# A change to a kernel

A Trainium2 kernel in raw Bass. Each change is traced through the code before it is run; then its result is given, and at the end why.

## The inputs

From the reference program:

~~~python
kernel_name = 'mk_vit_tower_postln_d2_tok_img768_r4_b79022'
~~~

The reference program's inputs, by name, type and shape:

~~~text
x: float32 [32, 3, 96, 96]
L0_tok_W: float32 [768, 192]
L0_tok_b: float32 [192]
L0_tok_positions: float32 [1, 192, 14, 14]
L0_tok_cls_embedding: float32 [1, 1, 192]
L0_attn_qkv_w: float32 [576, 192]
L0_attn_qkv_b: float32 [576]
L0_attn_ln_g: float32 [192]
L0_attn_ln_b: float32 [192]
L0_ffn_ln1_w: float32 [192]
L0_ffn_ln2_w: float32 [192]
L0_ffn_c_attn_w: float32 [576, 192]
L0_ffn_c_proj_w: float32 [192, 192]
L0_ffn_w_g: float32 [8, 192]
L0_ffn_c_fc: float32 [8, 192, 768]
L0_ffn_c_proj_e: float32 [8, 768, 192]
L1_attn_scale: float32 [12]
L1_attn_w_qkv: float32 [576, 192]
L1_attn_w_proj: float32 [192, 192]
L1_attn_b_proj: float32 [192]
L1_ffn_attn_q: float32 [4, 192, 768]
L1_ffn_attn_k: float32 [4, 192, 768]
L1_ffn_attn_v: float32 [4, 192, 768]
L1_ffn_attn_o: float32 [4, 768, 192]
L1_ffn_ffn_wi: float32 [4, 192, 768]
L1_ffn_ffn_wo: float32 [4, 768, 192]
L1_ffn_ln1: float32 [4, 192]
L1_ffn_ln2: float32 [4, 192]
L1_ffn_ln_f: float32 [192]
L1_ffn_rel_emb: float32 [32, 12]
L1_ffn_gate_w: float32 [2, 192, 8]
L1_ffn_moe_w1: float32 [2, 8, 192, 768]
L1_ffn_moe_w2: float32 [2, 8, 768, 192]
~~~

## The kernel

This version passes the check below. Parts that the changes do not touch are left out, as marked.

~~~python
from contextlib import ExitStack
import numpy as np
import concourse.bass as bass
from concourse import mybir
ALU = mybir.AluOpType
ACT = mybir.ActivationFunctionType
AX = mybir.AxisListType
F32 = mybir.dt.float32
F32R = mybir.dt.float32r
BF16 = mybir.dt.bfloat16
I32 = mybir.dt.int32
U32 = mybir.dt.uint32
B, CIN, IMGSZ, PATCH = 32, 3, 96, 16
GRID = IMGSZ // PATCH
NTOK = GRID * GRID + 1
C = 192
KC = C // 2
H = 12
IPG = 3
TG = IPG * NTOK
G = -(-B // IPG)
T = G * TG
T_REAL = B * NTOK
PD = CIN * PATCH * PATCH
PCH = PD // 128
F = 768
FC = F // 128
E = 8
TOP_K = 2
CAP = TOP_K * T_REAL // E
CAP += CAP % 2
LAYERS = 4
MOE_LAYERS = (1, 3)
NEG = -1.0e30
LN_EPS, RMS_EPS = 1e-5, 1e-6
SMALL_D = C // H
T5_D = 64
BLOCKS = [(0, 3), (3, 3), (6, 3), (9, 2)]
NB = len(BLOCKS)
BLOCK_OF = [b for b, (g0, n) in enumerate(BLOCKS) for _ in range(n)]
TP = TG + TG % 2
CX = 2 * 128
TL = 112
RSQRT_SEED = 1597463007.0
NEIGH, CAUSAL, DIAG, T5 = 0, 1, 2, 3
NATT = 3 + LAYERS
class Att:
# ... lines 48 to 61 left out
    def heads(self, u):
        if self.t5:
            return [(3 * (u // 2) + c, 64 * (u % 2)) for c in range(3)]
        return [(c, 32 * u) for c in range(3)]
    def head(self, chunk, start):
        return chunk * self.per_chunk + start // self.rows
ATTS = [Att(a) for a in range(NATT)]
def stages():
    out = [("att", 0), ("att", 1), ("ffn", 0), ("att", 2)]
    for l in range(LAYERS):
        out += [("att", T5 + l), ("ffn", 1 + l)]
    return out
SPARSE = (0, 2, 4)
GAT_RING = 4
HALVES = [(0, 6), (6, G)]
class Dispatch:
    def __init__(self, f):
        self.rows = 100 if f == 0 else 112
        self.parts = 3 if f == 0 else 2
        self.width = self.rows * self.parts
        self.per_expert = 1 if f == 0 else -(-T // self.width)
        self.tiles = E if f == 0 else (TOP_K * T + E * (self.width - 1)) // self.width
        self.units = E * self.per_expert + (0 if f == 0 else self.tiles - -(-TOP_K * T // self.width))
        self.stride = self.per_expert * self.width
DISPATCH = {f: Dispatch(f) for f in SPARSE}
class Blk:
    def __init__(self, load, groups=None, tile=None):
        self.load, self.groups, self.tile = load, groups, tile
def ffn_loads(f):
    if f == 0:
        return [("run", e) for e in range(E)]
    dense = ("run", E + (f - 1) + E * sum(1 for m in MOE_LAYERS if m < f - 1))
    if f in SPARSE:
        return [dense] + [("tile", k) for k in range(DISPATCH[f].tiles)] + [dense]
    return [dense]
LOADS, LOAD0 = [], {}
NRUNS = E + LAYERS + E * len(MOE_LAYERS)
_at = NRUNS
for _st in stages():
    LOAD0[_st] = len(LOADS)
    if _st[0] == "ffn":
        LOADS += [(_st, *_src) for _src in ffn_loads(_st[1])]
# ... lines 104 to 107 left out
NLOADS = len(LOADS)
NWEIGHTS = _at
DOWN = [r for r, load in enumerate(LOADS) if load[0][0] == "ffn"]
def ffn_blocks(f):
    r = LOAD0[("ffn", f)]
    dense = [(g0, n) for g0, n in BLOCKS]
    if f == 0:
        return [Blk(r + k, tile=k) for k in range(DISPATCH[f].tiles)]
    if f in SPARSE:
        n = DISPATCH[f].tiles
        return [Blk(r, groups=b) for b in dense[:2]] + [Blk(r + 1 + k, tile=k) for k in range(n)] \
            + [Blk(r + 1 + n, groups=b) for b in dense[2:]]
    return [Blk(r, groups=b) for b in dense]
FFN = {f: ffn_blocks(f) for f in range(LAYERS + 1)}
def qkv(a, g):
    return [(kind, g, j) for kind in ("Q", "K", "V") for j in range(ATTS[a].items)]
def first_block(a):
    s = ATTS[a]
    return [("QK", 0, j) for j in range(s.qk)] + [("V", 0, j) for j in range(s.vparts)]
def neigh_order():
# ... lines 128 to 130 left out
    for n in range(units + 3):
        g, u = divmod(n, 4)
        if u == 0:
# ... lines 134 to 144 left out
            if g == G:
                fill += [("next", x) for x in first_block(CAUSAL)]
            count, given, gap = len(fill), 0, 0
        if n == 8:
            out.append(("LATE",))
        if n in (24, 32):
            out.append(("W1", LOAD0[("att", CAUSAL)] + (n == 32)))
        steps = []
        if n < units:
# ... lines 154 to 174 left out
COMB_AT = {0: ((3, 0), (4, 2)), 1: ((5, 1), (6, 5)), 2: ((7, 3),), 3: ((8, 1),), 4: ((9, 1),), 5: ((10, 1),)}
def att_fill(a, g, last_stage, follower):
# ... lines 177 to 201 left out
    if last_stage in COMBINED and g < G:
        for c, k in COMB_AT.get(g, ()):
            slots[k].append(("prev", ("COMB", c)))
            if c + GAT_RING < G:
                slots[k].append(("prev", ("GAT", c + GAT_RING)))
    if a == DIAG and g >= 3:
        slots[4].append(("N2", g - 3))
    if ffn_next and 3 <= g < G:
# ... lines 210 to 217 left out
    if not ffn_next and g == G:
        slots[3] += [("next", x) for x in first_block(follower[1])]
    r = LOAD0[follower]
    if a == DIAG:
        slots[5] += {2: [("W1", r)], 9: [("W1", r + 1)], 10: [("W1", r + 2)]}.get(g, [])
    elif g == (2 if a == CAUSAL else 9):
        slots[5].append(("W1", r))
    if s.t5 and 1 <= g:
        slots[5].append(("OT", g - 1, 0))
    return slots
def att_order(a, last_stage, follower):
# ... lines 229 to 249 left out
    out += [("OT", G - 1, last), ("Y", G - 1)]
    if a == DIAG:
        out += [("N2", g) for g in range(G) if ("N2", g) not in out]
    return out
COMBINED = [("ffn", _f) for _f in SPARSE]
def dense_order(f):
    out = []
    before = []
    turns = [("A", g) for g in range(G - 3, G)]
    for b in range(NB):
        for m in range(FC):
# ... lines 261 to 267 left out
            if m == 2 and b < 2 and f < LAYERS:
                out.append(("W1", LOAD0[("att", T5 + f)] + b))
        out += before
        before = [("D", b, j) for j in range(BLOCKS[b][1])]
    if f < LAYERS:
        out.append(("W1", LOAD0[("att", T5 + f)] + 2))
    return out + before
def capacity_order():
# ... lines 276 to 278 left out
    for k in range(E):
        for m in range(FC):
            out.append(("U", k, m))
            if m == 2 and k + 1 < E:
                out += [("X", k + 1), ("W1", LOAD0[("ffn", 0)] + k + 1)]
            if k == E - 1 and m in (2, 4):
                out.append(("W1", LOAD0[("att", DIAG)] + m // 4))
            if m % 2 and k:
                out.append(("D", k - 1, m // 2))
# ... lines 288 to 291 left out
def routed_order(f, last):
# ... lines 293 to 295 left out
    n = DISPATCH[f].tiles
    r = LOAD0[("ffn", f)]
    out = []
    for b in range(2):
        for m in range(FC):
            out.append(("U", b, m))
            out += gates.get((b, m), [])
            if b and m % 2:
                out.append(("D", 0, m // 2))
    out += [("W1", r + 1), ("D", 1, 0), ("D", 1, 1), ("X", 0), ("D", 1, 2)]
    for k in range(n + 1):
        for m in range(FC):
            out.append(("U", 2 + k, m))
            if m == 2 and k + 1 < n:
                out.append(("X", k + 1))
            if m == 2 and (k < n or not last):
                out.append(("W1", r + k + 2))
            if k and m in (2, 5):
                out.append(("D", 1 + k, m // 3))
    out += [("GAT", 0), ("GAT", 1), ("GAT", 2), ("GAT", 3)]
    for m in range(FC):
        out.append(("U", 3 + n, m))
        if m % 2:
            out.append(("D", 2 + n, m // 2))
        if m >= (1 if last else 2) and (last or m < 5):
            g = m - (1 if last else 2)
            out += [("COMB", g), ("GAT", g + 4)]
        if m == 2 and not last:
            out.append(("W1", r + n + 3))
    out += [] if last else [("W1", r + n + 4), ("next", ("A", 0))]
    out.append(("D", 3 + n, 0))
    out += [] if last else [("next", ("A", 1))]
    out.append(("D", 3 + n, 1))
    out += [] if last else [("next", ("A", 2))]
    if last:
        for g in range(5, G):
            out.append(("COMB", g))
            out += [("GAT", g + 4)] if g + 4 < G else []
            if g == 5:
                out.append(("ROOT", 0))
            elif g < G - 1:
                out.append(("ADD", g - 6))
        out += [("ADD", 4), ("ADD", 5), ("ROOT", 1)]
        for g in range(6, G):
            out += [("ADD", g)]
            if g == 6:
                out.append(("ROOT", 2))
            if g > 6:
                out += [("FIN", g - 7)]
        out += [("ROOT", 3), ("FIN", 4), ("FIN", 5)] + [("FIN", g) for g in range(6, G)]
    return out
def ffn_order(f, last):
    if f == 0:
        return capacity_order()
    return routed_order(f, last) if f in SPARSE else dense_order(f)
def program():
    every = stages()
    out = []
    for i, st in enumerate(every):
        follower = every[i + 1] if i + 1 < len(every) else None
        if st == ("att", NEIGH):
            steps = neigh_order()
        else:
            steps = att_order(st[1], every[i - 1], follower) if st[0] == "att" else ffn_order(st[1], follower is None)
        for x in steps:
            out.append((follower, x[1]) if x[0] == "next" else (every[i - 1], x[1]) if x[0] == "prev" else (st, x))
    return out
PROGRAM = program()
def numbered():
    proj, score, turned, ready, norms = {}, {}, {}, {}, {}
    every = stages()
    after = dict(zip(every, every[1:] + [None]))
    for st, step in PROGRAM:
        key = (st, *step)
        if step[0] in ("TOK", "Q", "K", "QK", "V", "OT", "Y", "U"):
            proj[key] = len(proj)
        elif step[0] == "S" and st[1] != NEIGH:
            for e in range(2):
                score[(*key, e)] = len(score)
        elif step[0] in ("S", "L", "CNT", "D"):
            score[key] = len(score)
        elif step[0] in ("A", "X"):
            turned[key] = len(turned)
        dense_end = step[0] == "D" and st[1] not in SPARSE
        if step[0] in ("TOK", "Y", "N2") or (step[0] == "COMB" and st != ("ffn", LAYERS)) or (st == ("att", NEIGH) and step[0] == "PV" and step[2] == 3) \
                or dense_end:
            g = FFN[st[1]][step[1]].groups[0] + step[2] if dense_end else step[1]
            norms[(st, step[0], g)] = len(norms)
            ready[(st if step[0] == "TOK" else after[st], g)] = len(norms) - 1
    return proj, score, turned, ready, norms
PROJ, SCORE, TURNED, READY, NORMS = numbered()
SPLIT = [key for key in TURNED if key[0] != ("att", NEIGH)]
def att_load(a, step):
    r = LOAD0[("att", a)]
    if step[0] == "V":
        return r + (2 if ATTS[a].t5 else 1)
    return r + (step[2] // ATTS[a].chunks if ATTS[a].t5 else 0)
LAST_PROJ = {}
for _st, _step in PROGRAM:
    if _step[0] == "U":
        LAST_PROJ[FFN[_st[1]][_step[1]].load] = PROJ[(_st, *_step)]
    elif _step[0] in ("QK", "V") and _st[1] != NEIGH:
        LAST_PROJ[att_load(_st[1], _step)] = PROJ[(_st, *_step)]
OUTS = [(_st[1], _step[1], _step[2]) for _st, _step in PROGRAM if _step[0] == "PV"
        and (_step[2] == 3 if _st[1] == NEIGH else _step[2] == 1 or ATTS[_st[1]].t5)]
OUT_AT = {key: n for n, key in enumerate(OUTS)}
LAST_D = {}
for _st, _step in PROGRAM:
    if _step[0] == "D":
        LAST_D[FFN[_st[1]][_step[1]].load] = SCORE[(_st, *_step)]
LAST_X = {}
for _st, _step in PROGRAM:
    if _step[0] == "X":
        LAST_X[(_st[1], _step[1])] = TURNED[(_st, *_step)]
STORES = [(_st[1], FFN[_st[1]][_step[1]].tile) for _st, _step in PROGRAM
          if _step[0] == "D" and FFN[_st[1]][_step[1]].tile is not None
          and _step[2] == DISPATCH[_st[1]].parts - 1]
TOKENS_IN = [(_st[1], _step[1]) for _st, _step in PROGRAM if _step[0] == "X"]
SCATTERS = [(_st[1], _step[1]) for _st, _step in PROGRAM if _step[0] == "CNT"]
GATHERS = [(_st[1], _step[1]) for _st, _step in PROGRAM if _step[0] == "GAT"]
FIN_AT = {_step[1]: _i for _i, _step in enumerate(_s for _, _s in PROGRAM if _s[0] == "FIN")}
TABLE_F = [_f for _f in SPARSE if _f]
NORM_RING = 6
FW_RING = 2
PATCH_RING = 2
K_BEFORE, K_ONES, K_IOTA = [TG * i for i in range(3)]
Y_BAND, Y_BLOCK, Y_CAUSAL, Y_DIAG = [TG * i for i in range(4)]
Y_LNG, Y_LNB, Y_POS, Y_TOKB = [4 * TG + C * i for i in range(4)]
Y_WIDTH = 4 * TG + 4 * C
K_IDENT = 2 * TG + G * E
K_FULL = K_IDENT + TL
K_TRI = K_FULL + E * 6
K_STEP = K_TRI + E * E
NTILE = DISPATCH[2].tiles
K_TILE = K_STEP + NTILE * E
K_WIDTH = K_TILE + NTILE
FAR = 1 << 20
R_BPROJ, R_LNF = range(2)
GAIN = {("ffn", _f): _f for _f in range(LAYERS + 1)}
GAIN[("att", CAUSAL)] = LAYERS + 1
GAIN[("att", DIAG)] = LAYERS + 2
for _l in range(LAYERS):
    GAIN[("att", T5 + _l)] = LAYERS + 3 + _l
NGAIN = len(GAIN)
WG = {0: 0, 2: 1, 4: 2}
QK_SMALL = 4 * 32 * 3
AW_W = 4 * 2 * QK_SMALL + 2 * C
W_RING = 3
WO_W = FC * C
def tower(nc, patches, tok_w, consts, young, rows, gains, gates_w, head_scale, bias_src, edge,
          aw_neigh, wo_all, w1_all, w2_all, out, rows_in, rows_out):
    with ExitStack() as ctx:
        def sb(name, shape, dt=F32):
            return ctx.enter_context(nc.sbuf_tensor(name, shape, dt))
        def ps(name, shape):
            return ctx.enter_context(nc.psum_tensor(name, shape, F32))
        def sem(name):
            return ctx.enter_context(nc.semaphore(name))
        x = sb("x", [TG, G, C])
        held = sb("held", [TG, G, C])
        xn = sb("xn", [TL, G, CX])
        xa_hi = sb("xa_hi", [128, G, TP], F32R)
        xa_lo = sb("xa_lo", [128, G, TP], F32R)
        xb = sb("xb", [128, G, TP], F32R)
        tin = sb("tin", [TL, 2, 3, CX])
        tout = sb("tout", [TL, 2, 3, C])
        ta_hi = sb("ta_hi", [128, 2, 3 * 100], F32R)
        ta_lo = sb("ta_lo", [128, 2, 3 * 100], F32R)
        tb = sb("tb", [128, 2, 3 * 100], F32R)
        const = sb("const", [TL, K_WIDTH])
        row = sb("row", [TL, 2, C])
        gainf = sb("gainf", [128, 2, NGAIN])
        gatew = sb("gatew", [128, 2, 3, E])
        gate_hi = sb("gate_hi", [128, 2, 3, E], F32R)
        gate_lo = sb("gate_lo", [128, 2, 3, E], F32R)
        hscale = sb("hscale", [128, 3])
        identb = sb("identb", [TG, TG], BF16)
        maskb = sb("maskb", [TG, 3, 3, TG], BF16)
        relbias = sb("relbias", [TL, H, TG])
        wo = sb("wo", [128, WO_W])
        w1_in = sb("w1_in", [128, 2, F])
        w1_hi = sb("w1_hi", [128, W_RING, 2, F], F32R)
        w1_lo = sb("w1_lo", [128, W_RING, 2, F], F32R)
        w2 = sb("w2", [128, FW_RING, FC, C])
        v16 = sb("v16", [TG, 3, H, SMALL_D + 1])
        negmax = sb("negmax", [TG, 3])
        rden = sb("rden", [TG, H])
        stat = sb("stat", [TG, 6])
        mv = sb("mv", [TG, NORM_RING, 2])
        var = sb("var", [TG, NORM_RING])
        rs = sb("rs", [TG, NORM_RING])
        last_mv = sb("last_mv", [TG, G, 2])
        last_nr = sb("last_nr", [TG, 4, G])
        tmp = sb("tmp", [TG, 2])
        logit = sb("logit", [TG, G, E])
        best = sb("best", [TG, G, 8])
        best_at = sb("best_at", [TG, G, 8], U32)
        atf = sb("atf", [TG, G, 2])
        gap = sb("gap", [TG, G])
        egap = sb("egap", [TG, G])
        p1 = sb("p1", [TG, G])
        p2 = sb("p2", [TG, G])
        hot = sb("hot", [TG, G, 2, E])
        both = sb("both", [TG, 2, E])
        upto = sb("upto", [TG, E])
        rank = sb("rank", [TG, E])
        pick = sb("pick", [TG, 2, E])
        slot = sb("slot", [TG, G, 2])
        past = sb("past", [TG, 2])
        kept = sb("kept", [TG, G, 2])
        idx = sb("idx", [TL, G, 2], I32)
        t_n = sb("t_n", [1, E])
        t_tiles = sb("t_tiles", [1, E])
        t_ends = sb("t_ends", [1, E])
        t_wide = sb("t_wide", [1, NTILE, E])
        t_expert = sb("t_expert", [1, NTILE])
        t_unit = sb("t_unit", [1, NTILE])
        table = sb("table", [1, 2, NTILE], I32)
        with ExitStack() as neigh_only:
            def sn(name, shape):
                return neigh_only.enter_context(nc.sbuf_tensor(name, shape, F32))
            patch = sn("patch", [128, PATCH_RING, PCH, TG])
            tokw = sn("tokw", [128, PCH, C])
            aw_small = sn("aw_small", [KC + 1, AW_W])
            early = sn("early", [TL, Y_WIDTH])
            xband = sn("xband", [KC + 1, 2, 2, TG])
            xt = sn("xt", [KC + 1, 2, 2, TG])
            qt = sn("qt", [128, 2, 3, TG])
            kt = sn("kt", [128, 2, 3, TG])
            o_small = sn("o_small", [TG, 2, C])
        with ExitStack() as att_only:
            def sa(name, shape):
                return att_only.enter_context(nc.sbuf_tensor(name, shape, F32))
            qk = sa("qk", [128, 2, 12, 3 * TP])
            v64 = sa("v64", [TG, 3, H, T5_D + 1])
            prob = sa("prob", [TG, 4, 3, TG])
            probt = sa("probt", [TG, 4, 3, TG])
            o = sa("o", [TG, 2, F])
            ot = sa("ot", [128, 2, 6, TG])
        hid = sb("hid", [128, 2, FC, 3 * TP])
        ps_turn = ps("ps_turn", [128, 512])
        ps_proj = ps("ps_proj", [128, 2, 512])
        ps_score = ps("ps_score", [128, 2, 512])
        ps_pt = ps("ps_pt", [128, 512])
# ... lines 540 to 547 left out
        w1_rounded = sem("w1_rounded")
# ... lines 549 to 567 left out
        proj_full = sem("proj_full")
# ... lines 569 to 592 left out
        def young_row(at):
            return early[0:TG, at:at + C]
        def aw_part(at, n):
            return aw_small[:, at:at + 2 * n].rearrange("p (c n) -> p c n", c=2)
        def unit(a, g, u):
            return (a * G + g) * 4 + u
        NCONST, NLATE = 4, 5
        block = ctx.enter_context(nc.Block())
        @block.sync
        def _(sp):
            def load_const(dst, src, which):
                sp.dma_start(dst, src).then_inc(which, 16)
            def load_patch(g):
                if g >= PATCH_RING:
                    sp.wait_ge(proj_full, PROJ[(("att", 0), "TOK", g - PATCH_RING)] + 1)
                sp.dma_start(patch[:, g % PATCH_RING, :, :], patches[g]).then_inc(patch_in[g % PATCH_RING], 16)
            def load_wo(a):
                if a > CAUSAL:
                    sp.wait_ge(proj_full, PROJ[(("att", a - 1), "Y", G - 1)] + 1)
                sp.dma_start(wo[:], wo_all[a - CAUSAL]).then_inc(wo_in, 16)
            def load_w(r, second):
                source, at = LOADS[r][1:]
# ... lines 615 to 630 left out
            def next_load(r):
                if r < NLOADS and LOADS[r][1:] != ("tile", 0):
                    load_w(r, False)
            def next_down(r):
                n = DOWN.index(r) + FW_RING
                if n < len(DOWN) and LOADS[DOWN[n]][1:] != ("tile", 0):
                    load_w(DOWN[n], True)
            def tile_rows(where, f, k):
                d = DISPATCH[f]
                if f == 0:
                    return where[k]
                u = sp.value_load(table[0:1, 0, k:k + 1], min_val=0, max_val=d.units - 1)
                return where[bass.ds(u, 1), :, :].rearrange("o r n -> (o r) n")
            def load_rows(f, k):
                d = DISPATCH[f]
                n = TOKENS_IN.index((f, k))
                if k == 0:
                    sp.wait_ge(scattered, 32 * G * (SPARSE.index(f) + 1))
                if n >= 2:
                    sp.wait_ge(turn_full, LAST_X[TOKENS_IN[n - 2]] + 1)
                src = tile_rows(rows_in[f], f, k).rearrange("(s r) n -> r s n", r=d.rows)
                sp.dma_start(tin[0:d.rows, n % 2, 0:d.parts, :], src).then_inc(tin_in[n % 2], 16)
            def store_rows(st, step):
                f, (_, i, _) = st[1], step
                d = DISPATCH[f]
                k = FFN[f][i].tile
                n = STORES.index((f, k))
                for p in range(d.parts):
                    at = SCORE[(st, "D", i, p)]
                    sp.wait_ge(score_taken[at % 2], at // 2 + 1)
                dst = tile_rows(rows_out[f], f, k).rearrange("(s r) n -> r s n", r=d.rows)
                sp.dma_start(dst, tout[0:d.rows, n % 2, 0:d.parts, :]).then_inc(tout_out[n % 2], 16)
# ... lines 663 to 671 left out
            for dst, src in ((row[:], rows), (gainf[:], gains), (gatew[:], gates_w),
                             (hscale[:], head_scale), (relbias[:], bias_src)):
                load_const(dst, src, late_in)
            load_wo(CAUSAL)
            for g in range(PATCH_RING, G):
                load_patch(g)
            load_w(0, False)
            load_w(DOWN[0], True)
            load_w(DOWN[1], True)
            sp.wait_ge(spare_ready, 1)
            n = DISPATCH[0].units * DISPATCH[0].width // 96
# ... lines 683 to 690 left out
            for st, step in PROGRAM:
# ... lines 692 to 694 left out
                elif kind == "TAB":
                    sp.wait_ge(table_ready, TABLE_F.index(st[1]) + 1)
                    load_w(LOAD0[st] + 1, False)
                    load_w(LOAD0[st] + 1, True)
                    load_rows(st[1], 0)
                    load_rows(st[1], 1)
# ... lines 701 to 718 left out
        def _(pe):
            def proj_bank(key):
                n = PROJ[key]
                if n >= 2:
                    pe.wait_ge(proj_taken[n % 2], n // 2)
                return ps_proj[:, n % 2, :]
            def proj_out(key):
                n = PROJ[key]
                pe.wait_ge(proj_taken[n % 2], n // 2 + 1)
            def score_bank(key):
                n = SCORE[key]
                if n >= 2:
                    pe.wait_ge(score_taken[n % 2], n // 2)
                return ps_score[:, n % 2, :]
            def turn(st, g):
# ... lines 734 to 740 left out
                if st == ("att", NEIGH):
# ... lines 742 to 744 left out
                    for c in range(2):
                        last = pe.matmul(ps_turn[0:KC, (2 + c) * TG:(3 + c) * TG], src[:, g, c * KC:(c + 1) * KC],
                                         band, start=True, stop=True)
                elif st == ("att", DIAG):
                    pe.transpose(ps_turn[:, 0:TG], x[:, g, 0:128], ident)
                    for i in range(2):
                        last = pe.matmul(ps_turn[64 * i:64 * i + 64, TP:TP + TG], x[:, g, 128:C], ident, start=True,
                                         stop=True, skip_group_check=True)
                else:
                    for c in range(2):
                        last = pe.transpose(ps_turn[:, c * TP:c * TP + TG], xn[0:TG, g, c * 128:(c + 1) * 128], ident)
                last.then_inc(turn_full, 1)
            def turn_rows(st, k):
                d = DISPATCH[st[1]]
                n, at = TURNED[(st, "X", k)], TOKENS_IN.index((st[1], k))
                pe.wait_ge(xt_ready, n)
                pe.wait_ge(tin_in[at % 2], 16 * (at // 2 + 1))
                for p in range(d.parts):
                    for c, bank in enumerate((ps_turn, ps_pt)):
                        last = pe.transpose(bank[:, p * d.rows:(p + 1) * d.rows],
                                            tin[0:d.rows, at % 2, p, c * 128:(c + 1) * 128], tident[0:d.rows, 0:d.rows])
                last.then_inc(turn_full, 1)
            def neigh_step(st, step):
# ... lines 768 to 771 left out
                par = g % 2
                key = (st, *step)
                if kind == "A":
                    turn(st, g)
                elif kind == "TOK":
                    bank = proj_bank(key)
                    pe.wait_ge(patch_in[g % PATCH_RING], 16 * (g // PATCH_RING + 1))
                    for c in range(PCH):
                        last = pe.matmul(bank[0:TG, 0:C], patch[:, g % PATCH_RING, c, :], tokw[:, c, :],
                                         start=(c == 0), stop=(c == PCH - 1))
                    last.then_inc(proj_full, 1)
                elif kind in ("Q", "K"):
                    bank = proj_bank(key)
                    if step == ("Q", 0, 0):
                        pe.wait_ge(aw_in, 32)
                        pe.wait_ge(aw_scaled, 1)
                    pe.wait_ge(xt_ready, TURNED[(st, "A", g)] + 1)
                    which = 0 if kind == "Q" else 1
                    for i in range(3):
                        terms = []
                        for banded in range(2):
                            w = aw_part((2 * which + banded) * 2 * QK_SMALL, QK_SMALL)
                            for c in range(2):
                                k = KC + 1 if c == 0 else KC
                                src = xband[0:k, par, c, :] if banded else xt[0:k, par, c, :]
                                terms.append((w[0:k, c, i * 128:(i + 1) * 128], src))
                        for n, (w, src) in enumerate(terms):
                            last = pe.matmul(bank[:, i * TG:(i + 1) * TG], w, src, start=(n == 0),
                                             stop=(n == len(terms) - 1))
                    last.then_inc(proj_full, 1)
                elif kind == "V":
                    bank = proj_bank(key)
                    w = aw_part(8 * QK_SMALL, C)
                    for c in range(2):
                        k = KC + 1 if c == 0 else KC
                        last = pe.matmul(bank[0:TG, 0:C], xt[0:k, par, c, :], w[0:k, c, :], start=(c == 0),
                                         stop=(c == 1))
                    last.then_inc(proj_full, 1)
                elif kind == "S":
                    u = step[2]
                    bank = score_bank(key)
                    if u == 0:
                        for what in ("Q", "K", "V"):
                            proj_out((st, what, g, 0))
                    pe.matmul(bank[0:TG, 0:3 * TG], identb[:], maskb[:, NEIGH, :, :].rearrange("p h k -> p (h k)"),
                              start=True, stop=False, skip_group_check=True)
                    for i, (c, p) in enumerate(ATTS[NEIGH].heads(u)):
                        last = pe.matmul(bank[0:TG, i * TG:(i + 1) * TG], qt[p:p + 32, par, c, :],
                                         kt[p:p + 32, par, c, :], start=False, stop=True, skip_group_check=True)
                    last.then_inc(score_full, 1)
                elif kind == "PT":
                    turn_prob(NEIGH, g, step[2])
                elif kind == "PV":
                    u = step[2]
                    pe.wait_ge(pt_taken, unit(NEIGH, g, u) + 1)
                    if u == 0 and g:
                        pe.wait_ge(o_ready, g)
                    for i, (c, p) in enumerate(ATTS[NEIGH].heads(u)):
                        h = ATTS[NEIGH].head(c, p)
                        at = (h % 6) * (SMALL_D + 1)
                        last = pe.matmul(ps_o[0:TG, h // 6, at:at + SMALL_D + 1],
                                         probt[:, unit(NEIGH, g, u) % 4, i, :], v16[:, g % 3, h, :],
                                         start=True, stop=True, skip_group_check=True)
                    if u == 3:
                        last.then_inc(o_full, 1)
            def turn_prob(a, g, u):
                n = unit(a, g, u)
                pe.wait_ge(prob_ready, n + 1)
                if n:
                    pe.wait_ge(pt_taken, n)
                for i in range(3):
                    last = pe.transpose(ps_pt[0:TG, i * TG:(i + 1) * TG], prob[:, n % 4, i, :], ident)
                last.then_inc(pt_full, 1)
            def att_step(st, step):
                a = st[1]
                s = ATTS[a]
                kind, g = step[0], step[1]
                key = (st, *step)
                if kind == "A":
                    turn(st, g)
                elif kind == "QK":
                    _, b, j = step
                    g0, n = BLOCKS[b]
                    r = att_load(a, step)
                    slot = r % W_RING
                    bank = proj_bank(key)
                    if b == 0:
                        pe.wait_ge(w1_ready, r + 1)
                    if j == 0:
                        for x_g in range(g0, g0 + n):
                            pe.wait_ge(xt_ready, TURNED[(st, "A", x_g)] + 1)
                    at = (j % s.chunks if s.t5 else j) * 128
                    hi, lo, two = [t[:, g0:g0 + n, :].rearrange("p g t -> p (g t)") for t in (xa_hi, xa_lo, xb)]
                    terms = [(w1_hi, 0, hi), (w1_hi, 0, lo), (w1_lo, 0, hi), (w1_hi, 1, two), (w1_lo, 1, two)]
                    for i, (w, c, src) in enumerate(terms):
                        last = pe.matmul(bank[:, 0:n * TP], w[:, slot, c, at:at + 128], src, start=(i == 0),
                                         stop=(i == len(terms) - 1))
                    last.then_inc(proj_full, 1)
                elif kind == "V":
                    j = step[2]
                    r = att_load(a, step)
                    slot = r % W_RING
                    bank = proj_bank(key)
                    if g == 0:
                        pe.wait_ge(w1_ready, r + 1)
                    pe.wait_ge(xt_ready, TURNED[(st, "A", g)] + 1)
                    terms = [(xa_hi, w1_hi, 0), (xa_hi, w1_lo, 0), (xa_lo, w1_hi, 0), (xb, w1_hi, 1), (xb, w1_lo, 1)]
                    for i, (src, w, c) in enumerate(terms):
                        last = pe.matmul(bank[0:TG, 0:s.vwide], src[:, g, 0:TG],
                                         w[:, slot, c, j * s.vwide:(j + 1) * s.vwide], start=(i == 0),
                                         stop=(i == len(terms) - 1))
                    last.then_inc(proj_full, 1)
                elif kind == "S":
                    p = step[2]
                    banks = [score_bank((*key, e)) for e in range(2)]
                    b = BLOCK_OF[g]
                    if g == BLOCKS[b][0] and p == 0:
                        for j in (s.qk - 2, s.qk - 1):
                            proj_out((st, "QK", b, j))
                    t0 = (g - BLOCKS[b][0]) * TP
                    if s.pe_mask:
                        for bank in banks:
                            pe.matmul(bank[0:TG, 0:3 * TG], identb[:], maskb[:, a, :, :].rearrange("p h k -> p (h k)"),
                                      start=True, stop=False, skip_group_check=True)
                    for i in range(3):
                        for e, bank in enumerate(banks):
                            c, at = s.heads(2 * p + e)[i]
                            ins = pe.matmul(bank[0:TG, i * TG:(i + 1) * TG],
                                            qk[at:at + s.rows, b % 2, c, t0:t0 + TG],
                                            qk[at:at + s.rows, b % 2, s.chunks + c, t0:t0 + TG],
                                            start=not s.pe_mask, stop=True, skip_group_check=True)
                            if i == 2:
                                ins.then_inc(score_full, 1)
                elif kind == "PT":
                    turn_prob(a, g, step[2])
                elif kind == "PV":
                    p = step[2]
                    n = OUT_AT[(a, g, p if s.t5 else 1)]
                    pe.wait_ge(pt_taken, unit(a, g, 2 * p + 1) + 1)
                    pe.wait_ge(o_ready, OUT_AT[(a, g - 1, p)] + 1 if s.t5 and g else n)
                    if p == 0:
                        for j in range(s.vparts):
                            proj_out((st, "V", g, j))
                    v = v64 if s.t5 else v16
                    for e in range(2):
                        u = 2 * p + e
                        for i, (c, at) in enumerate(s.heads(u)):
                            h = s.head(c, at)
                            col = (h % 6) * (s.d + 1)
                            last = pe.matmul(ps_o[0:TG, h // 6, col:col + s.d + 1], probt[:, unit(a, g, u) % 4, i, :],
                                             v[:, g % 3, h, :], start=True, stop=True, skip_group_check=True)
                    if s.t5 or p:
                        last.then_inc(o_full, 1)
                elif kind == "OT":
                    bank = proj_bank(key)
                    j = step[2]
                    pe.wait_ge(o_ready, OUT_AT[(a, g, j if s.t5 else 1)] + 1)
                    for i, (c, n) in enumerate([(3 * j + i, 128) for i in range(3)] if s.t5 else [(0, 128), (1, 64)]):
                        last = pe.transpose(bank[0:n, i * TG:(i + 1) * TG], o[:, g % 2, c * 128:c * 128 + n], ident)
                    last.then_inc(proj_full, 1)
                elif kind == "Y":
                    bank = proj_bank(key)
                    for j in range(s.vparts):
                        proj_out((st, "OT", g, j))
                    if g == 0:
                        pe.wait_ge(wo_in, 16 * a)
                    w = wo[:].rearrange("p (c n) -> p c n", c=FC)
                    parts = [(c, 128) for c in range(6)] if s.t5 else [(0, 128), (1, 64)]
                    for c, n in parts:
                        last = pe.matmul(bank[0:TG, 0:C], ot[0:n, g % 2, c, :], w[0:n, c, :],
                                         start=(c == 0), stop=(c == len(parts) - 1))
                    last.then_inc(proj_full, 1)
            def ffn_step(st, step):
                f = st[1]
                kind = step[0]
                key = (st, *step)
                if kind == "A":
                    turn(st, step[1])
                elif kind == "L":
                    g = step[1]
                    bank = score_bank(key)
                    pe.wait_ge(xt_ready, TURNED[(st, "A", g)] + 1)
                    terms = [(xa_hi, gate_hi, 0), (xa_hi, gate_lo, 0), (xa_lo, gate_hi, 0), (xb, gate_hi, 1),
                             (xb, gate_lo, 1)]
                    for i, (src, w, c) in enumerate(terms):
                        last = pe.matmul(bank[0:TG, 0:E], src[:, g, 0:TG], w[:, c, WG[f], :], start=(i == 0),
                                         stop=(i == len(terms) - 1))
                    last.then_inc(score_full, 1)
                elif kind == "CNT":
                    bank = score_bank(key)
                    at = SCATTERS.index((f, step[1]))
                    pe.wait_ge(hot_ready, at + 1)
                    pe.matmul(bank[0:TG, 0:E], before_m, both[:, at % 2, :], start=True, stop=True)
                    pe.matmul(bank[0:TG, E:2 * E], ones_m, both[:, at % 2, :], start=True,
                              stop=True).then_inc(score_full, 1)
                elif kind == "X":
                    turn_rows(st, step[1])
                elif kind == "U":
                    _, i, m = step
                    b = FFN[f][i]
                    slot = b.load % W_RING
                    bank = proj_bank(key)
                    if m == 0:
                        pe.wait_ge(w1_ready, b.load + 1)
                    if b.tile is None:
                        g0, n = b.groups
                        width = n * TP
                        if m == 0:
                            pe.wait_ge(xt_ready, TURNED[(st, "A", g0 + n - 1)] + 1)
                        hi, lo, two = [t[:, g0:g0 + n, :].rearrange("p g t -> p (g t)") for t in (xa_hi, xa_lo, xb)]
                    else:
                        width = DISPATCH[f].width
                        if m == 0:
                            pe.wait_ge(xt_ready, TURNED[(st, "X", b.tile)] + 1)
                        at = TOKENS_IN.index((f, b.tile))
                        hi, lo, two = [t[:, at % 2, 0:width] for t in (ta_hi, ta_lo, tb)]
                    terms = [(w1_hi, 0, hi), (w1_hi, 0, lo), (w1_lo, 0, hi), (w1_hi, 1, two), (w1_lo, 1, two)]
                    for n, (w, c, src) in enumerate(terms):
                        last = pe.matmul(bank[:, 0:width], w[:, slot, c, m * 128:(m + 1) * 128], src, start=(n == 0),
                                         stop=(n == len(terms) - 1))
                    last.then_inc(proj_full, 1)
                elif kind == "D":
                    _, i, j = step
                    b = FFN[f][i]
                    down = DOWN.index(b.load)
                    slot = down % FW_RING
                    bank = score_bank(key)
                    if j == 0:
                        for m in (FC - 2, FC - 1):
                            proj_out((st, "U", i, m))
                        pe.wait_ge(w2_in[slot], 16 * (down // FW_RING + 1))
                    n = TG if b.tile is None else DISPATCH[f].rows
                    at = j * TP if b.tile is None else j * n
                    for m in range(FC):
                        last = pe.matmul(bank[0:n, 0:C], hid[:, i % 2, m, at:at + n], w2[:, slot, m, :],
                                         start=(m == 0), stop=(m == FC - 1))
                    last.then_inc(score_full, 1)
            pe.wait_ge(tok_in, 16)
            for st, step in PROGRAM:
                (neigh_step if st == ("att", NEIGH) else att_step if st[0] == "att" else ffn_step)(st, step)
        @block.scalar
        def _(act):
            def take_proj(key):
                n = PROJ[key]
                act.wait_ge(proj_full, n + 1)
                return ps_proj[:, n % 2, :], proj_taken[n % 2]
            def turned(st, g):
                n = TURNED[(st, "A", g)]
                act.wait_ge(turn_full, n + 1)
                if st == ("att", NEIGH):
# ... lines 1022 to 1026 left out
                    return
                if st == ("att", CAUSAL) and g == 0:
                    act.wait_ge(late_in, 16 * NLATE)
                f = GAIN[st]
# ... lines 1031 to 1033 left out
            def turned_rows(st, k):
                f = st[1]
                n = DISPATCH[f].width
                at = TOKENS_IN.index((f, k))
                act.wait_ge(turn_full, TURNED[(st, "X", k)] + 1)
                act.activation(ta_hi[:, at % 2, 0:n], ps_turn[:, 0:n], ACT.Copy, scale=gainf[:, 0, f:f + 1])
                act.activation(tb[:, at % 2, 0:n], ps_pt[:, 0:n], ACT.Copy,
                               scale=gainf[:, 1, f:f + 1]).then_inc(xhi_ready, 1)
            act.wait_ge(setup_done, 1)
            gates = 0
            for st, step in PROGRAM:
# ... lines 1045 to 1053 left out
                elif kind == "QK":
# ... lines 1055 to 1059 left out
                    if j < ATTS[a].chunks and a < T5:
                        scale = hscale[:, j:j + 1] if a == DIAG else float(SMALL_D) ** -0.5
                    act.activation(qk[:, b % 2, j, 0:n], bank[:, 0:n], ACT.Copy, scale=scale).then_inc(taken, 1)
                elif kind == "V" and st[1] != NEIGH:
# ... lines 1064 to 1108 left out
                elif kind == "W1":
                    r = step[1]
                    act.wait_ge(w1_raw, 16 * (r + 1))
                    if r >= W_RING:
                        act.wait_ge(proj_full, LAST_PROJ[r - W_RING] + 1)
                    act.activation(w1_hi[:, r % W_RING, :, :], w1_in[:], ACT.Copy).then_inc(w1_rounded, 1)
        @block.gpsimd
        def _(pool):
            steps = [0]
            def link(ins):
                steps[0] += 1
                ins.then_inc(pool_step, 1)
                pool.wait_ge(pool_step, steps[0])
            def scatter(f, g):
                n = SCATTERS.index((f, g))
                if n == 0:
                    pool.wait_ge(rows_zero, 48)
                pool.wait_ge(idx_ready, n + 1)
                pool.wait_ge(norm_done, READY[(("ffn", f), g)] + 1)
                dst = rows_in[f].rearrange("k r n -> (k r) n")
                for k in range(TOP_K):
                    pool.indirect_dma_start(dst, bass.IndirectOffsetOnAxis(idx[:, g, k:k + 1], 0), xn[:, g, :], None,
                                            bounds_check=DISPATCH[f].units * DISPATCH[f].width - 1,
                                            oob_is_err=False).then_inc(scattered, 16)
# ... lines 1133 to 1146 left out
            def norm(st, kind, g):
# ... lines 1148 to 1156 left out
                def centred(dst, src):
                    return pool.tensor_scalar(dst, src, mean, r, ALU.subtract, ALU.mult)
                def scaled(dst, src):
                    return pool.tensor_scalar(dst, src, r, None, ALU.mult)
# ... lines 1161 to 1164 left out
                elif kind == "N2":
                    last = (centred if st == ("att", NEIGH) else scaled)(xng, xg)
                elif st in (("att", NEIGH), ("att", DIAG)):
                    link(centred(xg, xg))
                    last = pool.tensor_copy(held[:, g, :], xg)
                elif st == ("ffn", 0):
                    last = centred(xg, xg)
                elif st == ("att", CAUSAL):
                    last = centred(xng, xg)
                else:
                    last = scaled(xng, xg)
                if (kind == "Y" and st != ("att", DIAG)) or kind == "N2" or (st[0] == "ffn" and st[1]):
                    link(last)
                    last = pool.tensor_copy(xn[0:TG, g, C:CX], xn[0:TG, g, 128:C])
# ... lines 1179 to 1193 left out
        def _(dve):
            steps = [0]
            def link(ins):
                steps[0] += 1
                ins.then_inc(dve_step, 1)
                dve.wait_ge(dve_step, steps[0])
            def tell(ins, which, value):
                ins.then_inc(which, 1)
                dve.wait_ge(which, value)
# ... lines 1203 to 1216 left out
            def norm_slot(key):
                n = NORMS[key]
                if n >= NORM_RING:
                    dve.wait_ge(norm_done, n - NORM_RING + 1)
                return n % NORM_RING
            def take_proj(key):
                n = PROJ[key]
                dve.wait_ge(proj_full, n + 1)
                return ps_proj[:, n % 2, :], proj_taken[n % 2], n // 2 + 1
            def take_score(key):
                n = SCORE[key]
                dve.wait_ge(score_full, n + 1)
                return ps_score[:, n % 2, :], score_taken[n % 2], n // 2 + 1
            def softmax_shift(st, g, u, key):
# ... lines 1231 to 1234 left out
                if ATTS[a].t5:
                    tell(dve.tensor_tensor(dst, scores, relbias[0:TG, 3 * u:3 * u + 3, :], ALU.add), taken, value)
                    scores = dst
                link(dve.tensor_reduce(negmax[:], scores, AX.X, ALU.max, negate=True))
                ins = dve.tensor_tensor(dst, scores, negmax[:].unsqueeze(2).to_broadcast([TG, 3, TG]), ALU.add)
                if ATTS[a].t5:
# ... lines 1241 to 1243 left out
            def divide(a, g, p):
# ... lines 1245 to 1247 left out
                view = ps_o[0:TG, :, 0:6 * (d + 1)].rearrange("p b (h d) -> p b h d", h=6)
                banks = [p] if ATTS[a].t5 else [0, 1]
                b0, nb = banks[0], len(banks)
                link(dve.reciprocal(rden[:, 6 * b0:6 * (b0 + nb)].rearrange("p (b h) -> p b h", b=nb),
                                    view[:, b0:b0 + nb, :, d]))
                dst = o_small if a == NEIGH else o
                for b in banks:
                    ins = dve.tensor_tensor(
                        dst[:, g % 2, b * 6 * d:(b + 1) * 6 * d].rearrange("p (h d) -> p h d", h=6),
                        view[:, b, :, 0:d],
                        rden[:, 6 * b:6 * b + 6].unsqueeze(2).to_broadcast([TG, 6, d]), ALU.mult)
                    if b != banks[-1]:
                        link(ins)
                tell(ins, o_ready, n + 1)
# ... lines 1262 to 1276 left out
            def late_setup():
                dve.wait_ge(late_in, 16 * NLATE)
                for a, at in ((CAUSAL, Y_CAUSAL), (DIAG, Y_DIAG)):
                    for i in range(3):
                        link(dve.tensor_copy(maskb[:, a, i, :], early[0:TG, at:at + TG]))
# ... lines 1282 to 1291 left out
            def scale_weights():
                dve.wait_ge(aw_in, 32)
                n = 2 * QK_SMALL
                s = float(SMALL_D) ** -0.5
                link(dve.tensor_scalar(aw_small[:, 0:n], aw_small[:, 0:n], 1.2 * s, None, ALU.mult))
                tell(dve.tensor_scalar(aw_small[:, n:2 * n], aw_small[:, n:2 * n], -0.2 * s, None, ALU.mult),
                     aw_scaled, 1)
            gates = 0
            for st, step in PROGRAM:
# ... lines 1301 to 1332 left out
                elif kind == "W1":
                    r = step[1]
                    dve.wait_ge(w1_rounded, r + 1)
                    slot_w = r % W_RING
                    link(dve.tensor_tensor(w1_lo[:, slot_w, 0, :], w1_in[:, 0, :],
                                           w1_hi[:, slot_w, 0, :].bitcast(F32), ALU.subtract))
                    tell(dve.tensor_tensor(w1_lo[0:64, slot_w, 1, :], w1_in[0:64, 1, :],
                                           w1_hi[0:64, slot_w, 1, :].bitcast(F32), ALU.subtract), w1_ready, r + 1)
                elif kind == "V" and st[1] == NEIGH:
                    g = step[1]
# ... lines 1343 to 1347 left out
                elif kind == "S":
                    if step[1:] == (0, 0) and st[1] == CAUSAL:
                        link(dve.memset(v64[:, :, :, T5_D:T5_D + 1], 1.0))
                    for e in range(2):
# ... lines 1352 to 1361 left out
                elif kind == "Y":
# ... lines 1363 to 1365 left out
                    norm_slot((st, "Y", g))
                    if a == DIAG:
                        tell(dve.scalar_tensor_tensor(out=x[:, g, :], in0=x[:, g, :], scalar=2.0, in1=y,
                                                      op0=ALU.mult, op1=ALU.add), taken, value)
# ... lines 1370 to 1374 left out
                elif kind == "N2":
# ... lines 1376 to 1378 left out
                    norm_slot((st, "N2", g))
                    rms = st == ("att", DIAG)
                    start_norm((st, "N2", g), x[:, g, :], rms, RMS_EPS if rms else LN_EPS)
                elif kind == "ROOT":
# ... lines 1383 to 1441 left out
                elif kind == "TAB":
                    f = st[1]
                    d = DISPATCH[f]
                    full = const[0:1, K_FULL:K_FULL + E * 6].rearrange("p (e i) -> p e i", e=E)
                    tri = const[0:1, K_TRI:K_TRI + E * E].rearrange("p (a b) -> p a b", a=E)
                    step_j = const[0:1, K_STEP:K_STEP + NTILE * E].rearrange("p (j e) -> p j e", j=NTILE)
                    link(dve.scalar_tensor_tensor(out=t_n[:], in0=iota[0:1, 0, :], scalar=-float(d.stride),
                                                  in1=upto[0:1, :], op0=ALU.mult, op1=ALU.add))
                    link(dve.tensor_tensor(t_wide[:, 0:6, :].rearrange("p i e -> p (i e)")
                                           .rearrange("p (e i) -> p e i", e=E),
                                           t_n[:].unsqueeze(2).to_broadcast([1, E, 6]), full, ALU.is_gt))
                    link(dve.tensor_reduce(t_tiles[:], t_wide[:, 0:6, :].rearrange("p i e -> p (i e)")
                                           .rearrange("p (e i) -> p e i", e=E), AX.X, ALU.add))
# ... lines 1455 to 1466 left out
                    link(dve.tensor_scalar(table[:, 0, :], t_unit[:], float(d.units - 1), None, ALU.min))
                    tell(dve.tensor_scalar(table[:, 1, :], t_expert[:], float(E - 1), float(LOADS[LOAD0[st]][2] + 1),
                                           ALU.min, ALU.add), table_ready, TABLE_F.index(f) + 1)
                elif kind == "GATE":
# ... lines 1471 to 1479 left out
                elif kind == "D":
# ... lines 1481 to 1489 left out
                    else:
                        g = b.groups[0] + j
                        tell(dve.tensor_tensor(x[:, g, :], bank[0:TG, 0:C], x[:, g, :], ALU.add), taken, value)
                        if f not in SPARSE:
                            norm_slot((st, "D", g))
                            start_norm((st, "D", g), x[:, g, :], True, RMS_EPS)
                elif kind == "COMB":
                    f, g = st[1], step[1]
# ... lines 1498 to 1513 left out
                    else:
                        start_norm(key, x[:, g, :], True, RMS_EPS)
def lay_out(inp):
    f = {k: np.asarray(v) for k, v in inp.items()}
# ... lines 1518 to 1522 left out
    def chunks(w, k):
        return w.reshape(-1, k, w.shape[-1]).transpose(1, 0, 2)
    def flat(w):
        return w.reshape(w.shape[0], -1)
# ... lines 1527 to 1536 left out
    const[:, K_IOTA:K_IOTA + G * E] = np.tile(np.arange(E), G)
    const[:, K_IDENT:K_IDENT + TL] = np.eye(TL)
    d = DISPATCH[2]
    const[:, K_FULL:K_FULL + E * 6] = np.tile(np.arange(6) * d.width, E)
# ... lines 1541 to 1556 left out
    def twice(w):
        return np.stack([w[:128], np.concatenate([w[128:], w[128:]])], 1)
    gains = np.ones((NGAIN, C), np.float32)
    gains[GAIN[("ffn", 0)]], gains[GAIN[("att", CAUSAL)]] = f["L0_ffn_ln2_w"], f["L0_ffn_ln1_w"]
    for l in range(LAYERS):
        gains[GAIN[("ffn", 1 + l)]], gains[GAIN[("att", T5 + l)]] = f["L1_ffn_ln2"][l], f["L1_ffn_ln1"][l]
# ... lines 1563 to 1578 left out
    def spread(w, at):
        out = np.zeros((w.shape[0], H, 32), np.float32)
        out[:, :, at:at + SMALL_D] = w.reshape(-1, H, SMALL_D)
        return out.reshape(-1, QK_SMALL)
    def with_bias(w, b):
        out = np.zeros((KC + 1, 2, w.shape[1]), np.float32)
        out[:KC] = chunks(w, KC)
        out[KC, 0] = b
        return flat(out)
# ... lines 1588 to 1591 left out
    def wide(w):
        return np.concatenate([w, np.zeros((C, F - w.shape[1]), np.float32)], 1)
# ... lines 1594 to 1614 left out
def kernel(**inputs):
# ... lines 1616 to 1621 left out
    args = [nc.dram_tensor(n, a.shape, F32, kind="ExternalInput").ap() for n, a in arrays.items()]
    out = nc.dram_tensor("out_dram", (T_REAL, C), F32, kind="ExternalOutput").ap()
    shapes = {f: (DISPATCH[f].units, DISPATCH[f].width) for f in (0, 2)}
    rows_in = {f: nc.dram_tensor(f"rows_in{f}", (*n, CX), F32, kind="Internal").ap() for f, n in shapes.items()}
    rows_out = {f: nc.dram_tensor(f"rows_out{f}", (*n, C), F32, kind="Internal").ap() for f, n in shapes.items()}
# ... lines 1627 to 1631 left out
~~~

## The check

Each version is built for the chip and then run in the instruction-level simulator with its race detector on. The run must end, and the outputs must be finite and agree with the reference within bounds. A version can fail by a data race, a semaphore race, a deadlock, NaN or inf, wrong values, a read of memory that it has not written, or a refusal by the build. The simulator fills memory that was never written with NaN and refuses most reads of bytes that still belong to an earlier tile.

## Change 1, to the kernel above

~~~diff
--- before.py
+++ after.py
@@ -416,6 +416,7 @@
 FIN_AT = {_step[1]: _i for _i, _step in enumerate(_s for _, _s in PROGRAM if _s[0] == "FIN")}
 TABLE_F = [_f for _f in SPARSE if _f]
 NORM_RING = 6
+DENSE = {CAUSAL: 4, DIAG: 4}
 FW_RING = 2
 PATCH_RING = 2
 K_BEFORE, K_ONES, K_IOTA = [TG * i for i in range(3)]
@@ -889,6 +890,11 @@
                         for j in (s.qk - 2, s.qk - 1):
                             proj_out((st, "QK", b, j))
                     t0 = (g - BLOCKS[b][0]) * TP
+                    if a in DENSE and g < (9 if a == DIAG else G):
+                        full = w1_hi[:, LOAD0[st] % W_RING, :, :].rearrange("p c n -> p (c n)")
+                        for _ in range(DENSE[a] * (3 if p == 0 and g == 0 else 1)):
+                            pe.matmul(banks[0], full[:, 0:128], full[:, 0:512], start=True, stop=True,
+                                      skip_group_check=True)
                     if s.pe_mask:
                         for bank in banks:
                             pe.matmul(bank[0:TG, 0:3 * TG], identb[:], maskb[:, a, :, :].rearrange("p h k -> p (h k)"),
~~~

### Trace

1. Hunk 1 adds a host dict `DENSE = {CAUSAL: 4, DIAG: 4}`, with no buffer behind it. Hunk 2, in `att_step` kind "S", adds PE matmuls for CAUSAL (all g) and DIAG (g < 9). There are 12 at g=0, p=0 and 4 at every other step. Both operands come from `w1_hi`, slot `LOAD0[st] % W_RING`. The output is `banks[0]`, one half of `ps_score`. No semaphore or allocation changes.

2. Names and shapes. `CAUSAL` and `DIAG` are set before `DENSE`. `st`, `a`, `g`, `p` and `banks` are bound before the new lines, and `full` and `_` clash with nothing in this branch. `w1_hi` is `[128, W_RING, 2, F]`, so one slot is [128, 2, 768]; flattened it is [128, 1536], contiguous, and 0:128 and 0:512 are in range. K is 128, stationary width 128, moving width 512, and the output `ps_score[:, n % 2, :]` is [128, 512] fp32, exactly 2 KiB. Both operands are F32R, the pairing QK uses. The Trainium skill's page on TensorE permits 128×512 moving operands, so the operands are legal.

3. Which slots? The first load is `load_w(0, False)`, and the W1 steps give CAUSAL two loads, r=0 and 1. `ffn_loads(0)` gives E=8 loads, r=2..9. DIAG's two are 10 and 11; the T5 follower's three are 12, 13, 14. Lines 104 to 107 are left out, but the W1 calls agree with these counts. CAUSAL therefore reads slot 0 and DIAG slot 10 % 3 = 1.

4. Is the slot written before the first read? `act.activation(w1_hi[:, r % W_RING, :, :], w1_in[:], ACT.Copy)` fills all 128 partitions and both halves. DVE's residual follows `w1_rounded` and raises `w1_ready` to r+1. PE waits `pe.wait_ge(w1_ready, r + 1)` in QK block 0 with r = LOAD0[st], before S of group 0 can use that QK. The upper half of chunk 1 is written by the same full copy, so no NaN enters. Closed.

5. Can CAUSAL's slot 0 be refilled under the reads? r=2, queued at g=2, goes to slot 2. Slot 0's next load is r=3, queued in `capacity_order` at k=0, m=2, after the whole CAUSAL stage. Its explicit wait is on `LAST_PROJ[0]`, the last CAUSAL QK, which precedes late S steps on PE and so does not itself cover them. Before that point, however, CAUSAL's V, OT and Y and then U(0,0) have passed through `proj_full`, with PV and Y depending on every score; ACT cannot reach r=3 before the last S results were consumed. Closed by program order and those data dependences.

6. DIAG's slot 1 is refilled by r=13, queued by `{2: [("W1", r)], 9: [("W1", r + 1)], ...}` in slot list 5 of g=9. r=12 at g=2 goes to slot 0. Does S(8) precede it? The new reads stop at g=8. The wait on `LAST_PROJ[10]` reaches no further than the last QK of block 3, which might be issued before S(8). The remaining order comes through the S(8) softmax: the score semaphore is raised by a matmul behind the dense ones, DVE consumes it, and probabilities follow ahead of the g=9 fill. The Trainium skill's TensorE page states that MATMULs start and complete in program order, so that later increment covers the dense reads. The exact lines of `att_order` and ACT's exponent are left out; nothing printed contradicts this, and g < 9 fits the refill point.

7. Is the score bank free? Both `score_bank` calls run first and wait `score_taken[n % 2]` to n // 2. With 44 NEIGH scores before, n is at least 44, so the n < 2 exemption never applies. If n=44, the wait is for 22 takes of bank 0, which covers all earlier readers, including those of any column. The wider write to partitions 111..127 and columns 333..511 stays in that same bank. No other engine's access can overlap.

8. Does the dense product leak into scores? Each dense matmul overwrites and sets bits in all quadrants. With `pe_mask`, the mask matmul has `start=True` over 111 partitions, four quadrants, clearing the bank's bits and overwriting columns 0:333; the heads then add. Without it, each head has `start=not s.pe_mask`, that is True, and overwrites. Columns beyond 333 keep junk, but the T5 and DIAG readers take `[0:TG, ...]` score columns, and later D, L and CNT begin with `start=True` over what they read.

9. Deadlock: no wait or increment is added, so all counts stand. `score_full` still rises once per bank at i == 2.

10. Forecast: the riskiest access is DIAG's read of slot 1 at g=8 against the refill by r=13, closed by the consumed S(8) scores and the g < 9 limit. The discarded products are overwritten by the mask matmul. The version is expected to pass.

Verdict before the run: it passes the check (chance of passing: 88 in 100).

### Result

The version passed the check. It also gave the right result on a Trainium2 chip.

## Why change 1 passed

A near version failed with a data race:

~~~text
RaceCondition: Single-core race (core 0)
READ(w1_hi) without proper synchronization with prior op WRITE(w1_hi) which is Activation instruction #550, but this READ is only synchronized with Activation instructions through #547.
Prior Instruction I-16464 : ACT Activation wait:S[proj_full]>=197 out=[dt.float32r@w1_hi_set+1536:[[4608, 128], [1, 1536]]] in=[dt.float32@w1_in_set:[[1536, 128], [1, 1536]], 0, 1, 0] func=ActivationFunctionType.Copy  update:S[w1_rounded]++1
[cut]
~~~

From that version to this one:

~~~diff
--- before.py
+++ after.py
@@ -891,5 +891,5 @@
                             proj_out((st, "QK", b, j))
                     t0 = (g - BLOCKS[b][0]) * TP
-                    if a in DENSE:
+                    if a in DENSE and g < (9 if a == DIAG else G):
                         full = w1_hi[:, LOAD0[st] % W_RING, :, :].rearrange("p c n -> p (c n)")
                         for _ in range(DENSE[a] * (3 if p == 0 and g == 0 else 1)):
~~~

The extra matmuls read `w1_hi` slot `LOAD0[st] % W_RING`, a ring slot that ACT later refills. DIAG's loads are r=10 and 11, so they read slot 1. `{2: [("W1", r)], 9: [("W1", r + 1)], 10: [("W1", r + 2)]}` with r=12 queues load 13, also slot 1, at g=9.

ACT's only printed wait on the readers of that slot is `act.wait_ge(proj_full, LAST_PROJ[r - W_RING] + 1)`. It covers the last DIAG QK and the matmuls that PE issued before it. It does not cover new reads issued after that QK.

The near version's message names this write: ACT, `wait:S[proj_full]>=197`, `w1_hi_set+1536`. 1536 is 2 × 768, the start of slot 1. Its `if a in DENSE:` lets the reads run on through g=9 and 10. The repair removes only DIAG's reads of those two groups, so a read there meets the write. The message has the write first: PE's waits order that read after ACT #547, while the write is #550.

`g < (9 if a == DIAG else G)` ends DIAG's reads at g=8, and the run found the remaining ones ordered. CAUSAL may run through all groups: its slot 0 is next refilled by load 3, queued in `capacity_order`; load 2, queued at CAUSAL's g=2, goes to slot 2.

The deciding rule, from the code and the message: a wait protects only the reads its count includes.

The trace in hindsight. The forecast was right. Step 6 decided it: slot 1, load 13 at g=9, and a wait that reaches no further than QK block 3. Step 6's order from the S(8) scores to the refill rested on left-out lines of `att_order`, `att_fill` and ACT; the passing run settles in the simulator that these reads are ordered, though not by which chain. Step 3 rested on left-out lines for the load count; the message's offset 1536, slot 1, fits load 13. Step 8's claim that the leftover products do not reach a score agrees with the right result in the simulator and on the chip.

To carry over. When matmuls with discarded results borrow a ring buffer as operand, find the next refill of that slot and check that its wait counts the new reads, or that another chain of waits orders all of them before it.
